# A change to a kernel

A Trainium2 kernel in Tile. Each change is traced through the code before it is run; then its result is given, and at the end why.

## The inputs

From the reference program:

~~~python
kernel_name = 'mk_macaron_d2_jaxref_r8_c251b0'
~~~

The reference program's inputs, by name, type and shape:

~~~text
L0_attn_hidden_states: float32 [4, 512, 128]
L0_attn_wq: float32 [128, 1024]
L0_attn_wk: float32 [128, 1024]
L0_attn_wv: float32 [128, 1024]
L0_attn_wo: float32 [1024, 128]
L0_attn_rel_emb: float32 [32, 16]
L0_ffn_W_r: float32 [128, 128]
L0_ffn_W_k: float32 [128, 128]
L0_ffn_W_v: float32 [128, 128]
L0_ffn_mu_r: float32 [128]
L0_ffn_mu_k: float32 [128]
L1_attn_Wz: float32 [128, 128]
L1_attn_bz: float32 [128]
L1_attn_Wh: float32 [128, 128]
L1_attn_bh: float32 [128]
L1_attn_gamma: float32 [128]
L1_attn_beta: float32 [128]
L1_ffn_wqkv: float32 [2, 128, 1536]
L1_ffn_q_scale: float32 [2, 64]
L1_ffn_k_scale: float32 [2, 64]
L1_ffn_wo: float32 [2, 512, 128]
L1_ffn_ln_g: float32 [2, 128]
L1_ffn_ln_b: float32 [2, 128]
L1_ffn_w1: float32 [2, 128, 682]
L1_ffn_b1: float32 [2, 682]
L1_ffn_w2: float32 [2, 341, 128]
L1_ffn_b2: float32 [2, 128]
~~~

## The kernel

This version passes the check below.

~~~python
from contextlib import ExitStack
import concourse.bass as bass
import concourse.tile as tile
from concourse import mybir
from concourse._compat import with_exitstack
FP = mybir.dt.float32
AF = mybir.ActivationFunctionType
ALU = mybir.AluOpType
AX = mybir.AxisListType
PSUM = bass.MemoryType.PSUM
DRAM = bass.MemoryType.DRAM
P = 128
B, T, D = 4, 512, 128
NT = T // P
EPS = 1e-5
H0, DK = 16, 64
NB, MAXD = 32, 128
NPAIR0 = H0 // 2
NREL = 2 * T - 1
WW = 2 * T - P
DEPTH, H1, DH, WIN = 2, 8, 64, 64
INNER = H1 * DH
HID = 341
NHC = 3
KEYS = WIN + P
QK_SCALE = 8.0
NEG = -1.0e30
BIG = 3.0e38
V_MUR, V_MUK, V_BZ, V_BH = 0, 1, 2, 3
V_LNG, V_LNB, V_B1A, V_B1G = 4, 6, 8, 14
NVEC = 20
R_GAMMA, R_BETA, R_B2, R_QK = 0, 128, 256, 512
NROW = R_QK + DEPTH * 2 * 2 * DH
@with_exitstack
def tile_macaron(ctx: ExitStack, tc: tile.TileContext, i: dict, out: bass.AP):
    nc = tc.nc
    const = ctx.enter_context(tc.tile_pool(name="const", bufs=1))
    psA = ctx.enter_context(tc.tile_pool(name="psA", bufs=2, space=PSUM))
    psT = ctx.enter_context(tc.tile_pool(name="psT", bufs=2, space=PSUM))
    psO = ctx.enter_context(tc.tile_pool(name="psO", bufs=2, space=PSUM))
    small = ctx.enter_context(tc.tile_pool(name="small", bufs=4))
    dram = ctx.enter_context(tc.tile_pool(name="dram", bufs=1, space=DRAM))
    def cload(name, shape, src, eng=None):
        t = const.tile(shape, FP, tag=name, name=name)
        (eng or nc.sync).dma_start(out=t, in_=src)
        return t
    x = const.tile([P, B, NT, D], FP, tag="x", name="x")
    for b in range(B):
        nc.sync.dma_start(out=x[:, b], in_=i["x"][b].rearrange("(n p) d -> p n d", p=P))
    ident = cload("ident", [P, P], i["ident"], nc.scalar)
    vecs = cload("vecs", [P, NVEC], i["vecs"], nc.scalar)
    w_r = cload("w_r", [D, D], i["L0_ffn_W_r"], nc.scalar)
    w_k = cload("w_k", [D, D], i["L0_ffn_W_k"], nc.scalar)
    w_v = cload("w_v", [D, D], i["L0_ffn_W_v"], nc.scalar)
    eps = const.tile([P, 1], FP, tag="eps", name="eps")
    nc.gpsimd.memset(eps, EPS)
    def vec(col, n=P):
        return vecs[:n, col : col + 1]
    def layernorm(src, dst):
        st = small.tile([P, NT, nc.vector.BN_STATS_DIM], FP, tag="st", name="st")
        mv = small.tile([P, NT, nc.vector.BN_AGGR_DIM], FP, tag="mv", name="mv")
        for t in range(NT):
            nc.vector.bn_stats(st[:, t, :], src[:, t, :])
            nc.vector.bn_aggr(mv[:, t, :], st[:, t, :])
        rstd = small.tile([P, NT], FP, tag="rstd", name="rstd")
        nc.scalar.activation(rstd, mv[:, :, 1], AF.Sqrt, bias=eps)
        nc.vector.reciprocal(rstd, rstd)
        for t in range(NT):
            nc.vector.tensor_scalar(
                dst[:, t, :], src[:, t, :], mv[:, t, 0:1], rstd[:, t : t + 1], ALU.subtract, ALU.mult
            )
    def transposed(src):
        pt = psT.tile([P, T], FP, tag="T", name="pt")
        for t in range(NT):
            nc.tensor.transpose(pt[:, t * P : (t + 1) * P], src[:, t, :], ident)
        return pt
    def rwkv(pool, b):
        xb = x[:, b]
        y = pool.tile([P, NT, D], FP, tag="y", name="y")
        layernorm(xb, y)
        pt = transposed(y)
        yT = pool.tile([P, T + 1], FP, tag="yT", name="yT")
        nc.gpsimd.memset(yT[:, 0:1], 0.0)
        nc.scalar.copy(yT[:, 1:], pt)
        diff = pool.tile([P, T], FP, tag="diff", name="diff")
        nc.gpsimd.tensor_tensor(diff, yT[:, 1:], yT[:, :T], ALU.subtract)
        xr = pool.tile([P, T], FP, tag="xr", name="xr")
        nc.vector.scalar_tensor_tensor(xr, diff, vec(V_MUR), yT[:, :T], ALU.mult, ALU.add)
        xk = pool.tile([P, T], FP, tag="xk", name="xk")
        nc.vector.scalar_tensor_tensor(xk, diff, vec(V_MUK), yT[:, :T], ALU.mult, ALU.add)
        pk = psO.tile([P, T], FP, tag="O", name="pk")
        nc.tensor.matmul(pk, lhsT=w_k, rhs=xk, start=True, stop=True)
        kr = pool.tile([P, T], FP, tag="kr", name="kr")
        nc.scalar.activation(kr, pk, AF.Relu)
        ka = pool.tile([P, T], FP, tag="ka", name="ka")
        nc.gpsimd.tensor_tensor(ka, kr, kr, ALU.mult)
        pr = psA.tile([P, 2, T], FP, tag="A", name="pr")
        for t in range(NT):
            s = slice(t * P, (t + 1) * P)
            nc.tensor.matmul(pr[:, 0, s], lhsT=xr[:, s], rhs=w_r, start=True, stop=True)
        for t in range(NT):
            s = slice(t * P, (t + 1) * P)
            nc.tensor.matmul(pr[:, 1, s], lhsT=ka[:, s], rhs=w_v, start=True, stop=True)
        r = pool.tile([P, T], FP, tag="r", name="r")
        nc.scalar.activation(r, pr[:, 0, :], AF.Sigmoid)
        m = pool.tile([P, T], FP, tag="m", name="m")
        nc.vector.tensor_tensor(m, pr[:, 1, :], r, ALU.mult)
        xf = xb.rearrange("p n d -> p (n d)")
        nc.vector.scalar_tensor_tensor(xf, m, 0.5, xf, ALU.mult, ALU.add)
    def attention(pool, w, b, bias):
        wq, wk, wv, wo = w
        xb = x[:, b]
        y = pool.tile([P, NT, D], FP, tag="y", name="y", bufs=1)
        layernorm(xb, y)
        pt = transposed(y)
        yT = pool.tile([P, T], FP, tag="yT", name="yT")
        nc.scalar.copy(yT, pt)
        v = pool.tile([P, NT, H0 * DK], FP, tag="v", name="v", bufs=1)
        for t in range(NT):
            pv = psA.tile([P, 2, T], FP, tag="A", name="pv")
            for g in range(2):
                nc.tensor.matmul(
                    pv[:, g, :], lhsT=yT[:, t * P : (t + 1) * P], rhs=wv[:, g * T : (g + 1) * T],
                    start=True, stop=True,
                )
            nc.scalar.copy(v[:, t, :], pv.rearrange("p g c -> p (g c)"))
        oT = pool.tile([P, NPAIR0, T], FP, tag="oT", name="oT", bufs=1)
        for pr in range(NPAIR0):
            c = slice(pr * P, (pr + 1) * P)
            pqk = psA.tile([P, 2, T], FP, tag="A", name="pqk")
            nc.tensor.matmul(pqk[:, 0, :], lhsT=wq[:, c], rhs=yT, start=True, stop=True)
            nc.tensor.matmul(pqk[:, 1, :], lhsT=wk[:, c], rhs=yT, start=True, stop=True)
            qkT = pool.tile([P, 2, T], FP, tag="qkT", name="qkT")
            nc.vector.tensor_copy(qkT[:, 0, :], pqk[:, 0, :])
            nc.scalar.copy(qkT[:, 1, :], pqk[:, 1, :])
            pT = [pool.tile([P, NT, T], FP, tag="pT", name="pT", bufs=3) for _ in range(2)]
            for q in range(NT):
                sc = psA.tile([P, 2, T], FP, tag="A", name="sc")
                for j in range(2):
                    hp = slice(j * DK, (j + 1) * DK)
                    nc.tensor.matmul(
                        sc[:, j, :], lhsT=qkT[hp, 0, q * P : (q + 1) * P], rhs=qkT[hp, 1, :],
                        start=True, stop=True,
                    )
                e = pool.tile([P, 2, T], FP, tag="e", name="e", bufs=3)
                nmx = small.tile([P, 2], FP, tag="nmx", name="nmx")
                sm = small.tile([P, 2], FP, tag="sm", name="sm")
                off = T - P - q * P
                for j in range(2):
                    nc.vector.tensor_tensor_reduce(
                        out=e[:, j, :], in0=sc[:, j, :], in1=bias[:, 2 * pr + j, off : off + T],
                        scale=-1.0, scalar=BIG, op0=ALU.add, op1=ALU.min, accum_out=nmx[:, j : j + 1],
                    )
                    nc.scalar.activation(
                        e[:, j, :], e[:, j, :], AF.Exp, bias=nmx[:, j : j + 1], scale=-1.0,
                        accum_out=sm[:, j : j + 1],
                    )
                nc.vector.reciprocal(sm, sm)
                nc.gpsimd.tensor_tensor(e, e, sm.unsqueeze(2).to_broadcast([P, 2, T]), ALU.mult)
                for j in range(2):
                    ptp = psT.tile([P, NT, P], FP, tag="T", name="ptp")
                    for k in range(NT):
                        nc.tensor.transpose(ptp[:, k, :], e[:, j, k * P : (k + 1) * P], ident)
                    dst = pT[j][:, :, q * P : (q + 1) * P]
                    if j == 0:
                        nc.vector.tensor_copy(dst, ptp)
                    else:
                        nc.scalar.copy(dst, ptp)
            po = psO.tile([P, T], FP, tag="O", name="po")
            for j in range(2):
                h = 2 * pr + j
                for k in range(NT):
                    nc.tensor.matmul(
                        po[j * DK : (j + 1) * DK, :], lhsT=v[:, k, h * DK : (h + 1) * DK],
                        rhs=pT[j][:, k, :], start=(k == 0), stop=(k == NT - 1),
                    )
            nc.vector.tensor_copy(oT[:, pr, :], po)
        pj = psO.tile([P, NT, D], FP, tag="O", name="pj")
        for t in range(NT):
            for pr in range(NPAIR0):
                nc.tensor.matmul(
                    pj[:, t, :], lhsT=oT[:, pr, t * P : (t + 1) * P], rhs=wo[:, pr, :],
                    start=(pr == 0), stop=(pr == NPAIR0 - 1),
                )
        nc.vector.tensor_tensor(xb, pj, xb, ALU.add)
    def local_layer(pool, l, xin):
        wqkv, wo, w1, w2 = wqkv_sb[l], wo1_sb[l], w1_sb[l], w2_sb[l]
        cs, sn = cos_sb[l], sin_sb[l]
        pt = transposed(xin)
        hT = pool.tile([P, WIN + T], FP, tag="hT", name="hT")
        nc.gpsimd.memset(hT[:, 0 : WIN + 1], 0.0)
        nc.scalar.copy(hT[0:64, WIN:], pt[0:64, :])
        nc.vector.tensor_copy(hT[64:128, WIN + 1 :], pt[64:128, : T - 1])
        qk = pool.tile([P, NT, 2 * INNER], FP, tag="qk", name="qk", bufs=1)
        ss = small.tile([P, NT, 2 * H1], FP, tag="ss", name="ss")
        for t in range(NT):
            pq = psA.tile([P, 2, INNER], FP, tag="A", name="pq")
            for g in range(2):
                nc.tensor.matmul(
                    pq[:, g, :], lhsT=hT[:, WIN + t * P : WIN + (t + 1) * P],
                    rhs=wqkv[:, g * INNER : (g + 1) * INNER], start=True, stop=True,
                )
            pqf = pq.rearrange("p g c -> p (g c)")
            nc.vector.tensor_copy(qk[:, t, :], pqf)
            sq = pool.tile([P, 2 * INNER], FP, tag="w", name="sq")
            nc.scalar.activation(sq, pqf, AF.Square)
            nc.vector.tensor_reduce(
                ss[:, t, :], sq.rearrange("p (h d) -> p h d", d=DH), AX.X, ALU.add
            )
        nc.vector.tensor_scalar(ss, ss, 1e-24, None, ALU.max)
        rn = small.tile([P, NT, 2 * H1], FP, tag="rn", name="rn")
        nc.scalar.activation(rn, ss, AF.Sqrt)
        nc.vector.reciprocal(rn, rn)
        v = pool.tile([P, NT + 1, INNER], FP, tag="v", name="v")
        for t in range(NT + 1):
            n = P if t < NT else WIN
            pv = psO.tile([P, INNER], FP, tag="O", name="pv")
            nc.tensor.matmul(
                pv[:n, :], lhsT=hT[:, t * P : t * P + n], rhs=wqkv[:, 2 * INNER :],
                start=True, stop=True,
            )
            nc.scalar.copy(v[:n, t, :], pv[:n, :])
        qT = pool.tile([P, H1 // 2, T], FP, tag="qT", name="qT")
        kT = pool.tile([P, H1 // 2, WIN + T], FP, tag="kT", name="kT")
        nc.gpsimd.memset(kT[:, :, 0:WIN], 0.0)
        for t in range(NT):
            a = qk[:, t, :].rearrange("p (h d) -> p h d", d=DH)
            nc.gpsimd.tensor_tensor(
                a, a, rn[:, t, :].unsqueeze(2).to_broadcast([P, 2 * H1, DH]), ALU.mult
            )
            u = pool.tile([P, 2 * INNER], FP, tag="u", name="u")
            w = pool.tile([P, 2 * INNER], FP, tag="w", name="w")
            a4 = qk[:, t, :].rearrange("p (g h d) -> p g h d", g=2, d=DH)
            u4 = u.rearrange("p (g h d) -> p g h d", g=2, d=DH)
            w4 = w.rearrange("p (g h d) -> p g h d", g=2, d=DH)
            half = DH // 2
            ct = cs[:, t].unsqueeze(2).to_broadcast([P, 2, H1, DH])
            st = sn[:, t].unsqueeze(2).to_broadcast([P, 2, H1, DH])
            nc.vector.tensor_tensor(u4, a4, ct, ALU.mult)
            nc.gpsimd.tensor_tensor(w4[..., :half], a4[..., half:], st[..., :half], ALU.mult)
            nc.gpsimd.tensor_tensor(w4[..., half:], a4[..., :half], st[..., half:], ALU.mult)
            nc.vector.tensor_tensor(u, u, w, ALU.add)
            for g in range(2):
                ptp = psT.tile([P, H1 // 2, P], FP, tag="T", name="ptp")
                for pr in range(H1 // 2):
                    c = g * INNER + pr * P
                    nc.tensor.transpose(ptp[:, pr, :], u[:, c : c + P], ident)
                if g == 0:
                    nc.scalar.copy(qT[:, :, t * P : (t + 1) * P], ptp)
                else:
                    nc.vector.tensor_copy(kT[:, :, WIN + t * P : WIN + (t + 1) * P], ptp)
        x1 = pool.tile([P, NT, D], FP, tag="x1", name="x1")
        for t in range(NT):
            e = pool.tile([P, H1, KEYS], FP, tag="e", name="e", bufs=3)
            nmx = small.tile([P, H1], FP, tag="nmx1", name="nmx")
            sm = small.tile([P, H1], FP, tag="sm1", name="sm")
            mask = mask_sb[:, 0 if t == 0 else 1, :]
            for r in range(2):
                sc = psA.tile([P, 2, 2, T // 2], FP, tag="A", name="sc")
                for pp in range(2):
                    for j in range(2):
                        pr = 2 * r + pp
                        hp = slice(j * DH, (j + 1) * DH)
                        nc.tensor.matmul(
                            sc[:, j, pp, :KEYS], lhsT=qT[hp, pr, t * P : (t + 1) * P],
                            rhs=kT[hp, pr, t * P : t * P + KEYS], start=True, stop=True,
                        )
                for pp in range(2):
                    for j in range(2):
                        h = 2 * (2 * r + pp) + j
                        nc.vector.tensor_tensor_reduce(
                            out=e[:, h, :], in0=sc[:, j, pp, :KEYS], in1=mask, scale=-1.0, scalar=BIG,
                            op0=ALU.add, op1=ALU.min, accum_out=nmx[:, h : h + 1],
                        )
                        nc.scalar.activation(
                            e[:, h, :], e[:, h, :], AF.Exp, bias=nmx[:, h : h + 1], scale=-1.0,
                            accum_out=sm[:, h : h + 1],
                        )
            nc.vector.reciprocal(sm, sm)
            nc.gpsimd.tensor_tensor(e, e, sm.unsqueeze(2).to_broadcast([P, H1, KEYS]), ALU.mult)
            po = psO.tile([P, H1 // 2, P], FP, tag="O", name="po")
            for r in range(2):
                pt1 = psT.tile([P, 4, P], FP, tag="T", name="pt1")
                pt2 = psT.tile([P, 4, P], FP, tag="T", name="pt2")
                for hh in range(4):
                    h = 4 * r + hh
                    nc.tensor.transpose(pt1[:, hh, :], e[:, h, 0:P], ident)
                    nc.tensor.transpose(pt2[:WIN, hh, :], e[:, h, P:KEYS], ident)
                e1 = pool.tile([P, 4, P], FP, tag="e1", name="e1")
                e2 = pool.tile([WIN, 4, P], FP, tag="e2", name="e2")
                nc.scalar.copy(e1, pt1)
                nc.vector.tensor_copy(e2, pt2[:WIN])
                for hh in range(4):
                    h = 4 * r + hh
                    o = po[(h % 2) * DH : (h % 2 + 1) * DH, h // 2, :]
                    c = slice(h * DH, (h + 1) * DH)
                    nc.tensor.matmul(o, lhsT=v[:, t, c], rhs=e1[:, hh, :], start=True, stop=False)
                    nc.tensor.matmul(o, lhsT=v[:WIN, t + 1, c], rhs=e2[:, hh, :], start=False, stop=True)
            oT = pool.tile([P, H1 // 2, P], FP, tag="oT", name="oT")
            nc.scalar.copy(oT, po)
            pj = psO.tile([P, D], FP, tag="O", name="pj")
            for pr in range(H1 // 2):
                nc.tensor.matmul(
                    pj, lhsT=oT[:, pr, :], rhs=wo[:, pr, :], start=(pr == 0), stop=(pr == H1 // 2 - 1)
                )
            nc.vector.tensor_tensor(x1[:, t, :], pj, xin[:, t, :], ALU.add)
        ps = psO.tile([P, NT, D // 2], FP, tag="O", name="ps")
        nc.tensor.matmul(ps, lhsT=shift_sb[:, 0, :], rhs=x1[:, :, D // 2 :], start=True, stop=False)
        nc.tensor.matmul(
            ps[:, 1:, :], lhsT=shift_sb[:, 1, :], rhs=x1[:, : NT - 1, D // 2 :], start=False, stop=True
        )
        hs = pool.tile([P, NT, D], FP, tag="hs", name="hs")
        nc.gpsimd.tensor_copy(hs[:, :, : D // 2], x1[:, :, : D // 2])
        nc.scalar.copy(hs[:, :, D // 2 :], ps)
        layernorm(hs, hs)
        pt = transposed(hs)
        hn = pool.tile([P, T], FP, tag="hn", name="hn")
        nc.vector.tensor_scalar(hn, pt, vec(V_LNG + l), vec(V_LNB + l), ALU.mult, ALU.add)
        hid = pool.tile([P, NHC, T], FP, tag="hid", name="hid", bufs=1)
        for c in range(NHC):
            n = min(P, HID - c * P)
            pag = psA.tile([P, 2, T], FP, tag="A", name="pag")
            for g in range(2):
                c0 = g * HID + c * P
                nc.tensor.matmul(pag[:n, g, :], lhsT=w1[:, c0 : c0 + n], rhs=hn, start=True, stop=True)
            ge = pool.tile([P, T], FP, tag="ge", name="ge")
            nc.scalar.activation(ge[:n], pag[:n, 1, :], AF.Gelu, bias=vec(V_B1G + l * NHC + c, n))
            nc.vector.scalar_tensor_tensor(
                hid[:n, c, :], pag[:n, 0, :], vec(V_B1A + l * NHC + c, n), ge[:n], ALU.add, ALU.mult
            )
        pf = psO.tile([P, NT, D], FP, tag="O", name="pf")
        for t in range(NT):
            for c in range(NHC):
                n = min(P, HID - c * P)
                nc.tensor.matmul(
                    pf[:, t, :], lhsT=hid[:n, c, t * P : (t + 1) * P], rhs=w2[:n, c, :],
                    start=(c == 0), stop=(c == NHC - 1),
                )
        b2 = rows[:, R_B2 + l * D : R_B2 + (l + 1) * D].unsqueeze(1).to_broadcast([P, NT, D])
        nc.gpsimd.tensor_tensor(x1, x1, b2, ALU.add)
        x2 = pool.tile([P, NT, D], FP, tag="x2", name="x2")
        nc.vector.tensor_tensor(x2, pf, x1, ALU.add)
        return x2
    def local_stage(b):
        xb = x[:, b]
        y = lpool.tile([P, NT, D], FP, tag="y", name="y")
        layernorm(xb, y)
        for l in range(DEPTH):
            y = local_layer(lpool, l, y)
        nc.vector.scalar_tensor_tensor(xb, y, 0.5, xb, ALU.mult, ALU.add)
    def recurrence(pool, b):
        xb = x[:, b]
        y = pool.tile([P, NT, D], FP, tag="y", name="y")
        layernorm(xb, y)
        pt = transposed(y)
        yT = pool.tile([P, T], FP, tag="yT", name="yT")
        nc.scalar.copy(yT, pt)
        pzh = psA.tile([P, 2, T], FP, tag="A", name="pzh")
        nc.tensor.matmul(pzh[:, 0, :], lhsT=w_z, rhs=yT, start=True, stop=True)
        nc.tensor.matmul(pzh[:, 1, :], lhsT=w_h, rhs=yT, start=True, stop=True)
        co = pool.tile([P, T], FP, tag="co", name="co")
        nc.scalar.activation(co, pzh[:, 0, :], AF.Sigmoid, bias=nbz, scale=-1.0)
        z = pool.tile([P, T], FP, tag="z", name="z")
        nc.scalar.activation(z, pzh[:, 0, :], AF.Sigmoid, bias=vec(V_BZ))
        sg = pool.tile([P, T], FP, tag="sg", name="sg")
        nc.scalar.activation(sg, pzh[:, 1, :], AF.Sigmoid, bias=vec(V_BH))
        ra = pool.tile([P, T], FP, tag="ra", name="ra")
        nc.vector.tensor_scalar(ra, pzh[:, 1, :], vec(V_BH), 0.0, ALU.add, ALU.max)
        nc.vector.scalar_tensor_tensor(ra, sg, 0.5, ra, ALU.min, ALU.add)
        nc.gpsimd.tensor_tensor(z, z, ra, ALU.mult)
        hT = pool.tile([P, T], FP, tag="hT", name="hT")
        nc.vector.tensor_tensor_scan(hT, co, z, 0.0, ALU.mult, ALU.add)
        pn = psT.tile([P, NT, D], FP, tag="T", name="pn")
        for t in range(NT):
            nc.tensor.transpose(pn[:, t, :], hT[:, t * P : (t + 1) * P], ident)
        hn = pool.tile([P, NT, D], FP, tag="hn", name="hn")
        nc.scalar.copy(hn, pn)
        layernorm(hn, hn)
        gamma = rows[:, R_GAMMA : R_GAMMA + D].unsqueeze(1).to_broadcast([P, NT, D])
        beta = rows[:, R_BETA : R_BETA + D].unsqueeze(1).to_broadcast([P, NT, D])
        nc.gpsimd.tensor_tensor(y, y, beta, ALU.add)
        nc.gpsimd.tensor_tensor(hn, hn, gamma, ALU.mult)
        nc.vector.tensor_tensor(hn, hn, y, ALU.add)
        nc.vector.tensor_tensor(xb, xb, hn, ALU.add)
    with tc.tile_pool(name="l0w", bufs=1) as l0w:
        w0 = []
        for n in ("wq", "wk", "wv"):
            t = l0w.tile([D, H0 * DK], FP, tag=n, name=n)
            nc.sync.dma_start(out=t, in_=i["L0_attn_" + n])
            w0.append(t)
        t = l0w.tile([P, NPAIR0, D], FP, tag="wo", name="wo")
        nc.sync.dma_start(out=t, in_=i["L0_attn_wo"].rearrange("(c p) d -> p c d", p=P))
        w0.append(t)
        tdram = dram.tile([H0, NREL], FP, tag="tdram", name="tdram")
        with tc.tile_pool(name="rel", bufs=1) as rpool:
            rel = rpool.tile([NB, H0], FP, tag="rel", name="rel")
            nc.scalar.dma_start(out=rel, in_=i["L0_attn_rel_emb"])
            onehot = rpool.tile([NB, NREL], FP, tag="onehot", name="onehot")
            nc.scalar.dma_start(out=onehot, in_=i["onehot"])
            trow = rpool.tile([H0, NREL], FP, tag="trow", name="trow")
            prel = psA.tile([P, 2, T], FP, tag="A", name="prel")
            nc.tensor.matmul(prel[:H0, 0, :], lhsT=rel, rhs=onehot[:, :T], start=True, stop=True)
            nc.tensor.matmul(prel[:H0, 1, : T - 1], lhsT=rel, rhs=onehot[:, T:], start=True, stop=True)
            nc.scalar.copy(trow[:, :T], prel[:H0, 0, :])
            nc.scalar.copy(trow[:, T:], prel[:H0, 1, : T - 1])
            nc.sync.dma_start(out=tdram, in_=trow)
        rows = const.tile([P, NROW], FP, tag="rows", name="rows")
        nc.scalar.dma_start(out=rows, in_=i["rows"].partition_broadcast(P))
        wqkv_sb, wo1_sb, w1_sb, w2_sb, cos_sb, sin_sb = [], [], [], [], [], []
        for l in range(DEPTH):
            wqkv_sb.append(cload(f"wqkv{l}", [D, 3 * INNER], i["L1_ffn_wqkv"][l]))
            wo1_sb.append(
                cload(f"wo{l}", [P, H1 // 2, D], i["L1_ffn_wo"][l].rearrange("(c p) d -> p c d", p=P))
            )
            w1_sb.append(cload(f"w1{l}", [D, 2 * HID], i["L1_ffn_w1"][l]))
            t = const.tile([P, NHC, D], FP, tag=f"w2{l}", name=f"w2{l}")
            nf = HID // P
            nc.sync.dma_start(
                out=t[:, :nf, :], in_=i["L1_ffn_w2"][l, : nf * P].rearrange("(c p) d -> p c d", p=P)
            )
            nc.sync.dma_start(out=t[: HID - nf * P, nf, :], in_=i["L1_ffn_w2"][l, nf * P :])
            w2_sb.append(t)
            cos_sb.append(cload(f"cos{l}", [P, NT, 2, DH], i["cos"], nc.scalar))
            sin_sb.append(cload(f"sin{l}", [P, NT, 2, DH], i["sin"], nc.scalar))
        shift_sb = cload("shift", [P, 2, P], i["shift"], nc.scalar)
        mask_sb = cload("mask", [P, 2, KEYS], i["mask"], nc.scalar)
        w_z = cload("w_z", [D, D], i["L1_attn_Wz"], nc.scalar)
        w_h = cload("w_h", [D, D], i["L1_attn_Wh"], nc.scalar)
        with tc.tile_pool(name="rwkv1", bufs=2) as pool:
            for b in range(B):
                rwkv(pool, b)
        nbz = const.tile([P, 1], FP, tag="nbz", name="nbz")
        nc.vector.tensor_scalar(nbz, vec(V_BZ), -1.0, None, ALU.mult)
        for l in range(DEPTH):
            for tab, which in ((cos_sb[l], 0), (sin_sb[l], 1)):
                c0 = R_QK + (2 * l + which) * 2 * DH
                sc = rows[:, c0 : c0 + 2 * DH].unsqueeze(1).to_broadcast([P, NT, 2 * DH])
                tf = tab.rearrange("p n g d -> p n (g d)")
                nc.gpsimd.tensor_tensor(tf, tf, sc, ALU.mult)
        with tc.tile_pool(name="bias", bufs=1) as bpool:
            bias = bpool.tile([P, H0, WW], FP, tag="bias", name="bias")
            with tc.tile_pool(name="shear", bufs=3) as pool:
                flip = pool.tile([P, P], FP, tag="flip", name="flip", bufs=1)
                nc.scalar.dma_start(out=flip, in_=i["flip"])
                for h in range(H0):
                    u = pool.tile([P, WW], FP, tag="u", name="u")
                    nc.sync.dma_start(
                        out=u, in_=bass.AP(tdram.tensor, tdram.offset + h * NREL, [[1, P], [1, WW]])
                    )
                    pu = psA.tile([P, 2, T], FP, tag="A", name="pu")
                    for g in range(2):
                        s = slice(g * WW // 2, (g + 1) * WW // 2)
                        nc.tensor.matmul(
                            pu[:, g, : WW // 2], lhsT=flip, rhs=u[:, s], start=True, stop=True
                        )
                    nc.scalar.copy(
                        bias[:, h, :].rearrange("p (g c) -> p g c", g=2), pu[:, :, : WW // 2]
                    )
            with tc.tile_pool(name="attn", bufs=2) as pool:
                for b in range(B):
                    attention(pool, w0, b, bias)
    with tc.tile_pool(name="rwkv2", bufs=2) as pool:
        for b in range(B):
            rwkv(pool, b)
    with tc.tile_pool(name="local1", bufs=2) as lpool:
        for b in range(B):
            local_stage(b)
    with tc.tile_pool(name="recur", bufs=2) as pool:
        for b in range(B):
            recurrence(pool, b)
    with tc.tile_pool(name="local2", bufs=2) as lpool:
        for b in range(B):
            local_stage(b)
            nc.sync.dma_start(out=out[b].rearrange("(n p) d -> p n d", p=P), in_=x[:, b])
def _constants():
    import numpy as np
    f4 = np.float32
    ident = np.eye(P, dtype=f4)
    flip = np.ascontiguousarray(ident[::-1])
    shift = np.zeros((P, 2, P), f4)
    shift[np.arange(P - 1), 0, np.arange(1, P)] = 1.0
    shift[P - 1, 1, 0] = 1.0
    rel = np.arange(-(T - 1), T)
    far = np.abs(rel)
    start = np.array([8, 12, 16, 23, 32, 46, 64, 91])
    bucket = np.where(far < 8, far, 7 + (far[:, None] >= start).sum(1)) + np.where(rel > 0, NB // 2, 0)
    onehot = (np.arange(NB)[:, None] == bucket).astype(f4)
    p, c = np.arange(P)[:, None], np.arange(KEYS)[None, :]
    seen = (c >= p) & (c <= p + WIN)
    mask = np.stack([seen & (c >= WIN), seen], axis=1)
    mask = np.where(mask, f4(0.0), f4(NEG)).astype(f4)
    half = np.arange(0, DH, 2, dtype=f4)
    inv = (f4(1.0) / f4(10000.0) ** (half / f4(DH))).astype(f4)
    t = np.arange(T, dtype=f4)
    freqs = (t[:, None] * inv[None, :]).astype(f4).astype(np.float64)
    base = ((half + f4(0.4 * DH)) / f4(1.4 * DH)).astype(np.float64)
    scale = base[None, :] ** (((t - T // 2) / f4(WIN // 2)).astype(np.float64)[:, None])
    def table(a, signed):
        q, k = QK_SCALE * a * scale, a / scale
        both = np.stack([np.concatenate([-v if signed else v, v], axis=1) for v in (q, k)], axis=1)
        return np.ascontiguousarray(both.reshape(NT, P, 2, DH).transpose(1, 0, 2, 3).astype(f4))
    return {
        "ident": ident, "flip": flip, "shift": shift, "onehot": onehot, "mask": mask,
        "cos": table(np.cos(freqs), False), "sin": table(np.sin(freqs), True),
    }
_WEIGHTS = [
    "L0_attn_wq", "L0_attn_wk", "L0_attn_wv", "L0_attn_wo", "L0_attn_rel_emb",
    "L1_attn_Wz", "L1_attn_Wh", "L1_ffn_wqkv", "L1_ffn_wo", "L1_ffn_w1", "L1_ffn_w2",
]
def _packed(inputs):
    import numpy as np
    vecs = np.zeros((P, NVEC), np.float32)
    vecs[:, V_MUR], vecs[:, V_MUK] = inputs["L0_ffn_mu_r"], inputs["L0_ffn_mu_k"]
    vecs[:, V_BZ], vecs[:, V_BH] = inputs["L1_attn_bz"], inputs["L1_attn_bh"]
    for l in range(DEPTH):
        vecs[:, V_LNG + l], vecs[:, V_LNB + l] = inputs["L1_ffn_ln_g"][l], inputs["L1_ffn_ln_b"][l]
        for c in range(NHC):
            n = min(P, HID - c * P)
            b1 = inputs["L1_ffn_b1"][l]
            vecs[:n, V_B1A + l * NHC + c] = b1[c * P : c * P + n]
            vecs[:n, V_B1G + l * NHC + c] = b1[HID + c * P : HID + c * P + n]
    parts = [inputs["L1_attn_gamma"], inputs["L1_attn_beta"], *inputs["L1_ffn_b2"]]
    for l in range(DEPTH):
        q, k = inputs["L1_ffn_q_scale"][l], inputs["L1_ffn_k_scale"][l]
        half = DH // 2
        parts += [q, k, q[half:], q[:half], k[half:], k[:half]]
    return {"vecs": vecs, "rows": np.concatenate(parts).astype(np.float32)}
def kernel(**inputs):
    import numpy as _np
    import concourse.bacc as _bacc
    import concourse.tile as _tile
    from concourse import mybir as _mybir
    from concourse.bass_utils import run_bass_kernel_spmd as _run
    inputs = {k: _np.asarray(v) for k, v in inputs.items()}
    sent = {"x": inputs["L0_attn_hidden_states"]}
    sent |= {k: inputs[k] for k in _WEIGHTS} | _packed(inputs) | _constants()
    sent |= {k: inputs[k].T for k in ("L0_ffn_W_r", "L0_ffn_W_k", "L0_ffn_W_v")}
    nc = _bacc.Bacc("TRN2", target_bir_lowering=False, num_devices=1)
    arrays, args = {}, {}
    for name, a in sent.items():
        a = _np.ascontiguousarray(a)
        arrays[f"in_{name}_dram"] = a
        args[name] = nc.dram_tensor(
            f"in_{name}_dram", a.shape, _mybir.dt.from_np(a.dtype), kind="ExternalInput"
        ).ap()
    out = nc.dram_tensor("out_0_dram", (B, T, D), FP, kind="ExternalOutput").ap()
    with _tile.TileContext(nc) as tc:
        tile_macaron(tc, args, out)
    r = _run(nc, [arrays], core_ids=[0])
    return r.results[0]["out_0_dram"]
~~~

## The check

Each version is built for the chip and then run in the instruction-level simulator with its race detector on. The run must end, and the outputs must be finite and agree with the reference within bounds. A version can fail by a data race, a semaphore race, a deadlock, NaN or inf, wrong values, a read of memory that it has not written, or a refusal by the build. The simulator fills memory that was never written with NaN and refuses most reads of bytes that still belong to an earlier tile. Tile gives a tile its slot at its first write; tiles of one tag take their slots in the order in which the code first writes them, while other ready work may be reordered; a deadlock over slots is found when the kernel is built.

## Change 1, to the kernel above

~~~diff
--- before.py
+++ after.py
@@ -107,82 +107,159 @@
         nc.vector.tensor_tensor(m, pr[:, 1, :], r, ALU.mult)
         xf = xb.rearrange("p n d -> p (n d)")
         nc.vector.scalar_tensor_tensor(xf, m, 0.5, xf, ALU.mult, ALU.add)
-    def attention(pool, w, b, bias):
+    def pe(ins):
+        return tc.keep_in_program_order(ins)
+    def attention(pool, w, tdram):
+        AHEAD = 3
         wq, wk, wv, wo = w
-        xb = x[:, b]
-        y = pool.tile([P, NT, D], FP, tag="y", name="y", bufs=1)
-        layernorm(xb, y)
-        pt = transposed(y)
-        yT = pool.tile([P, T], FP, tag="yT", name="yT")
-        nc.scalar.copy(yT, pt)
-        v = pool.tile([P, NT, H0 * DK], FP, tag="v", name="v", bufs=1)
-        for t in range(NT):
-            pv = psA.tile([P, 2, T], FP, tag="A", name="pv")
+        units = [(pr, b) for pr in range(NPAIR0) for b in range(B)]
+        yTs, oTs, biases, qkTs, vs, es, pTs = {}, {}, {}, {}, {}, {}, {}
+        flip = pool.tile([P, P], FP, tag="flip", name="flip", bufs=1)
+        nc.scalar.dma_start(out=flip, in_=i["flip"])
+        def prepare(b):
+            y = pool.tile([P, NT, D], FP, tag="y", name="y")
+            layernorm(x[:, b], y)
+            pt = psT.tile([P, T], FP, tag="T", name="pt")
+            for t in range(NT):
+                pe(nc.tensor.transpose(pt[:, t * P : (t + 1) * P], y[:, t, :], ident))
+            yTs[b] = pool.tile([P, T], FP, tag=f"yT{b}", name="yT", bufs=1)
+            nc.scalar.copy(yTs[b], pt)
+            oTs[b] = pool.tile([P, NPAIR0, T], FP, tag=f"oT{b}", name="oT", bufs=1)
+        def shear_load(pr):
+            us = []
+            for j in range(2):
+                u = pool.tile([P, WW], FP, tag="u", name="u", bufs=4)
+                nc.sync.dma_start(
+                    out=u,
+                    in_=bass.AP(tdram.tensor, tdram.offset + (2 * pr + j) * NREL, [[1, P], [1, WW]]),
+                )
+                us.append(u)
+            return us
+        def shear(pr, j, u):
+            if j == 0:
+                biases[pr] = pool.tile([P, 2, WW], FP, tag="bias", name="bias")
+            pu = psA.tile([P, 2, T], FP, tag="A", name="pu")
             for g in range(2):
-                nc.tensor.matmul(
-                    pv[:, g, :], lhsT=yT[:, t * P : (t + 1) * P], rhs=wv[:, g * T : (g + 1) * T],
-                    start=True, stop=True,
-                )
-            nc.scalar.copy(v[:, t, :], pv.rearrange("p g c -> p (g c)"))
-        oT = pool.tile([P, NPAIR0, T], FP, tag="oT", name="oT", bufs=1)
-        for pr in range(NPAIR0):
+                s = slice(g * WW // 2, (g + 1) * WW // 2)
+                pe(nc.tensor.matmul(pu[:, g, : WW // 2], lhsT=flip, rhs=u[:, s], start=True, stop=True))
+            nc.scalar.copy(
+                biases[pr][:, j, :].rearrange("p (g c) -> p g c", g=2), pu[:, :, : WW // 2]
+            )
+        def project(n):
+            pr, b = units[n]
             c = slice(pr * P, (pr + 1) * P)
             pqk = psA.tile([P, 2, T], FP, tag="A", name="pqk")
-            nc.tensor.matmul(pqk[:, 0, :], lhsT=wq[:, c], rhs=yT, start=True, stop=True)
-            nc.tensor.matmul(pqk[:, 1, :], lhsT=wk[:, c], rhs=yT, start=True, stop=True)
-            qkT = pool.tile([P, 2, T], FP, tag="qkT", name="qkT")
-            nc.vector.tensor_copy(qkT[:, 0, :], pqk[:, 0, :])
-            nc.scalar.copy(qkT[:, 1, :], pqk[:, 1, :])
-            pT = [pool.tile([P, NT, T], FP, tag="pT", name="pT", bufs=3) for _ in range(2)]
-            for q in range(NT):
-                sc = psA.tile([P, 2, T], FP, tag="A", name="sc")
+            pe(nc.tensor.matmul(pqk[:, 0, :], lhsT=wq[:, c], rhs=yTs[b], start=True, stop=True))
+            pe(nc.tensor.matmul(pqk[:, 1, :], lhsT=wk[:, c], rhs=yTs[b], start=True, stop=True))
+            qkTs[n] = pool.tile([P, 2, T], FP, tag="qkT", name="qkT")
+            nc.vector.tensor_copy(qkTs[n][:, 0, :], pqk[:, 0, :])
+            nc.scalar.copy(qkTs[n][:, 1, :], pqk[:, 1, :])
+        def values(n):
+            pr, b = units[n]
+            pv = psO.tile([P, NT, P], FP, tag="O", name="pv")
+            for t in range(NT):
+                pe(nc.tensor.matmul(
+                    pv[:, t, :], lhsT=yTs[b][:, t * P : (t + 1) * P], rhs=wv[:, pr * P : (pr + 1) * P],
+                    start=True, stop=True,
+                ))
+            vs[n] = pool.tile([P, NT, P], FP, tag="v", name="v", bufs=3)
+            nc.scalar.copy(vs[n], pv)
+        def scores(s):
+            n, q = divmod(s, NT)
+            pr, b = units[n]
+            qkT, bias = qkTs[n], biases[pr]
+            sc = psA.tile([P, 2, T], FP, tag="A", name="sc")
+            for j in range(2):
+                hp = slice(j * DK, (j + 1) * DK)
+                pe(nc.tensor.matmul(
+                    sc[:, j, :], lhsT=qkT[hp, 0, q * P : (q + 1) * P], rhs=qkT[hp, 1, :],
+                    start=True, stop=True,
+                ))
+            e = pool.tile([P, 2, T], FP, tag="e", name="e", bufs=AHEAD + 1)
+            nmx = small.tile([P, 2], FP, tag="nmx", name="nmx")
+            sm = small.tile([P, 2], FP, tag="sm", name="sm")
+            off = T - P - q * P
+            for j in range(2):
+                nc.vector.tensor_tensor_reduce(
+                    out=e[:, j, :], in0=sc[:, j, :], in1=bias[:, j, off : off + T],
+                    scale=-1.0, scalar=BIG, op0=ALU.add, op1=ALU.min, accum_out=nmx[:, j : j + 1],
+                )
+                nc.scalar.activation(
+                    e[:, j, :], e[:, j, :], AF.Exp, bias=nmx[:, j : j + 1], scale=-1.0,
+                    accum_out=sm[:, j : j + 1],
+                )
+            nc.vector.reciprocal(sm, sm)
+            nc.gpsimd.tensor_tensor(e, e, sm.unsqueeze(2).to_broadcast([P, 2, T]), ALU.mult)
+            es[s] = e
+        def turn(s):
+            n, q = divmod(s, NT)
+            e, hf = es.pop(s), q // 2
+            if q % 2 == 0:
+                pTs[n, hf] = pool.tile([P, 2, NT, 2 * P], FP, tag="pT", name="pT", bufs=2)
+            for j in range(2):
+                ptp = psT.tile([P, NT, P], FP, tag="T", name="ptp")
+                for k in range(NT):
+                    pe(nc.tensor.transpose(ptp[:, k, :], e[:, j, k * P : (k + 1) * P], ident))
+                dst = pTs[n, hf][:, j, :, (q % 2) * P : (q % 2 + 1) * P]
+                if j == 0:
+                    nc.vector.tensor_copy(dst, ptp)
+                else:
+                    nc.scalar.copy(dst, ptp)
+        def weigh(n, hf):
+            pr, b = units[n]
+            pT = pTs.pop((n, hf))
+            po = psO.tile([P, 2 * P], FP, tag="O", name="po")
+            for k in range(NT):
                 for j in range(2):
-                    hp = slice(j * DK, (j + 1) * DK)
-                    nc.tensor.matmul(
-                        sc[:, j, :], lhsT=qkT[hp, 0, q * P : (q + 1) * P], rhs=qkT[hp, 1, :],
-                        start=True, stop=True,
-                    )
-                e = pool.tile([P, 2, T], FP, tag="e", name="e", bufs=3)
-                nmx = small.tile([P, 2], FP, tag="nmx", name="nmx")
-                sm = small.tile([P, 2], FP, tag="sm", name="sm")
-                off = T - P - q * P
-                for j in range(2):
-                    nc.vector.tensor_tensor_reduce(
-                        out=e[:, j, :], in0=sc[:, j, :], in1=bias[:, 2 * pr + j, off : off + T],
-                        scale=-1.0, scalar=BIG, op0=ALU.add, op1=ALU.min, accum_out=nmx[:, j : j + 1],
-                    )
-                    nc.scalar.activation(
-                        e[:, j, :], e[:, j, :], AF.Exp, bias=nmx[:, j : j + 1], scale=-1.0,
-                        accum_out=sm[:, j : j + 1],
-                    )
-                nc.vector.reciprocal(sm, sm)
-                nc.gpsimd.tensor_tensor(e, e, sm.unsqueeze(2).to_broadcast([P, 2, T]), ALU.mult)
-                for j in range(2):
-                    ptp = psT.tile([P, NT, P], FP, tag="T", name="ptp")
-                    for k in range(NT):
-                        nc.tensor.transpose(ptp[:, k, :], e[:, j, k * P : (k + 1) * P], ident)
-                    dst = pT[j][:, :, q * P : (q + 1) * P]
-                    if j == 0:
-                        nc.vector.tensor_copy(dst, ptp)
-                    else:
-                        nc.scalar.copy(dst, ptp)
-            po = psO.tile([P, T], FP, tag="O", name="po")
-            for j in range(2):
-                h = 2 * pr + j
-                for k in range(NT):
-                    nc.tensor.matmul(
-                        po[j * DK : (j + 1) * DK, :], lhsT=v[:, k, h * DK : (h + 1) * DK],
-                        rhs=pT[j][:, k, :], start=(k == 0), stop=(k == NT - 1),
-                    )
-            nc.vector.tensor_copy(oT[:, pr, :], po)
-        pj = psO.tile([P, NT, D], FP, tag="O", name="pj")
-        for t in range(NT):
-            for pr in range(NPAIR0):
-                nc.tensor.matmul(
-                    pj[:, t, :], lhsT=oT[:, pr, t * P : (t + 1) * P], rhs=wo[:, pr, :],
-                    start=(pr == 0), stop=(pr == NPAIR0 - 1),
-                )
-        nc.vector.tensor_tensor(xb, pj, xb, ALU.add)
+                    pe(nc.tensor.matmul(
+                        po[j * DK : (j + 1) * DK, :], lhsT=vs[n][:, k, j * DK : (j + 1) * DK],
+                        rhs=pT[:, j, k, :], start=(k == 0), stop=(k == NT - 1),
+                    ))
+            nc.vector.tensor_copy(oTs[b][:, pr, hf * 2 * P : (hf + 1) * 2 * P], po)
+        def finish(b):
+            pj = psO.tile([P, NT, D], FP, tag="O", name="pj")
+            for t in range(NT):
+                for pr in range(NPAIR0):
+                    pe(nc.tensor.matmul(
+                        pj[:, t, :], lhsT=oTs[b][:, pr, t * P : (t + 1) * P], rhs=wo[:, pr, :],
+                        start=(pr == 0), stop=(pr == NPAIR0 - 1),
+                    ))
+            nc.vector.tensor_tensor(x[:, b], pj, x[:, b], ALU.add)
+        us = shear_load(0)
+        for j in range(2):
+            shear(0, j, us[j])
+        us = shear_load(1)
+        prepare(0)
+        project(0)
+        values(0)
+        for s in range(AHEAD):
+            scores(s)
+        for s in range(len(units) * NT):
+            n, q = divmod(s, NT)
+            pr, b = units[n]
+            more = n + 1 < len(units)
+            if q == 0 and more:
+                if n < B - 1:
+                    prepare(n + 1)
+                project(n + 1)
+            if s + AHEAD < len(units) * NT:
+                scores(s + AHEAD)
+            turn(s)
+            if q == 0 and n > 0:
+                weigh(n - 1, 1)
+                if n - 1 >= len(units) - B:
+                    finish(units[n - 1][1])
+            if q == 1 and b == B - 2 and pr + 1 < NPAIR0:
+                shear(pr + 1, 0, us[0])
+            if q == 3 and b == B - 2 and pr + 1 < NPAIR0:
+                shear(pr + 1, 1, us[1])
+                us = shear_load(pr + 2) if pr + 2 < NPAIR0 else None
+            if q == 2:
+                weigh(n, 0)
+                if more:
+                    values(n + 1)
+        weigh(len(units) - 1, 1)
+        finish(B - 1)
     def local_layer(pool, l, xin):
         wqkv, wo, w1, w2 = wqkv_sb[l], wo1_sb[l], w1_sb[l], w2_sb[l]
         cs, sn = cos_sb[l], sin_sb[l]
@@ -437,28 +514,8 @@
                 sc = rows[:, c0 : c0 + 2 * DH].unsqueeze(1).to_broadcast([P, NT, 2 * DH])
                 tf = tab.rearrange("p n g d -> p n (g d)")
                 nc.gpsimd.tensor_tensor(tf, tf, sc, ALU.mult)
-        with tc.tile_pool(name="bias", bufs=1) as bpool:
-            bias = bpool.tile([P, H0, WW], FP, tag="bias", name="bias")
-            with tc.tile_pool(name="shear", bufs=3) as pool:
-                flip = pool.tile([P, P], FP, tag="flip", name="flip", bufs=1)
-                nc.scalar.dma_start(out=flip, in_=i["flip"])
-                for h in range(H0):
-                    u = pool.tile([P, WW], FP, tag="u", name="u")
-                    nc.sync.dma_start(
-                        out=u, in_=bass.AP(tdram.tensor, tdram.offset + h * NREL, [[1, P], [1, WW]])
-                    )
-                    pu = psA.tile([P, 2, T], FP, tag="A", name="pu")
-                    for g in range(2):
-                        s = slice(g * WW // 2, (g + 1) * WW // 2)
-                        nc.tensor.matmul(
-                            pu[:, g, : WW // 2], lhsT=flip, rhs=u[:, s], start=True, stop=True
-                        )
-                    nc.scalar.copy(
-                        bias[:, h, :].rearrange("p (g c) -> p g c", g=2), pu[:, :, : WW // 2]
-                    )
-            with tc.tile_pool(name="attn", bufs=2) as pool:
-                for b in range(B):
-                    attention(pool, w0, b, bias)
+        with tc.tile_pool(name="attn", bufs=2) as pool:
+            attention(pool, w0, tdram)
     with tc.tile_pool(name="rwkv2", bufs=2) as pool:
         for b in range(B):
             rwkv(pool, b)
~~~

### Trace

1. The diff, hunk by hunk.
 - New helper `pe(ins)` passes a TensorE instruction to `tc.keep_in_program_order`.
 - `attention(pool, w, tdram)` is rebuilt as a pipeline over 32 units `(pr, b)`, with 128 steps and AHEAD=3. In `pool` the SBUF tags are `flip`, `y`, `yT0..3`, `oT0..3`, `u`, `bias`, `qkT`, `v`, `e` and `pT`. PSUM tags stay A, T and O.
 - `pT` becomes half a unit, [P,2,NT,2*P]; `v` becomes one pair, [P,NT,P]; `bias` becomes one pair, [P,2,WW]. `weigh` puts k outside and j inside.
 - The call site drops the pools `bias` and `shear` and leaves one pool `attn` with bufs=2, inside `l0w`.

2. Indices of the pipeline. At s=0: n=0, q=0, so `prepare(1)`, `project(1)`, `scores(3)`, `turn(0)`. `project(1)` reads `yTs[1]`, written by `prepare(1)` just before. At n=2, `prepare(3)` runs; at n=3 none does, and all four yT exist. Middle step s=64: n=16, pr=4, b=0; `project(17)`, `scores(67)` (unit 16, q=3), `turn(64)`, `weigh(15,1)`. Last step s=127: no scores, `turn(127)`, then `weigh(31,1)` and `finish(3)`. `finish` for b=0,1,2 runs at n=29,30,31 after `weigh(n-1,1)`, so all eight pairs and both halves of oT are written. The dictionary reads all have writers.

3. Does any tag starve under the forced PE order?
 - `e`: `scores(s+3)` takes its slot before `turn(s)` frees one; live are s..s+3, four tiles against bufs=4.
 - `qkT`: `project(n+1)` comes when unit n still owes q=3, and unit n-1 scored its last tile at s=4(n-1). Two live, two slots.
 - `pT`: at q=0 the new half 0 stands beside (n-1,1); (n-1,0) was read at q=2 of n-1. At q=2 half 1 stands beside (n,0), since (n-1,1) was read at q=0. Two slots suffice.
 - `v`: n and n+1 live after q=2, bufs=3. `u`: two loads of two, with the next pair loaded only after the two shears; four slots.
 No slot waits on an instruction placed behind its own writer.

4. Bias lifetime. Pair pr+1 is sheared at b=2, q=1 and q=3. Its first score is requested at b=3, q=1 (s+3 = q 0 of the next pair). Pair pr-1 was last scored in the preceding group of units, so its slot is free at the shear. For pr=0, `us` holds pair 1 from `shear_load(1)`; for pr=6, `us` becomes None after use and pr=7 never reads it. The largest address within a row of tdram is 127+895=1022, inside NREL=1023. Closed by `biases[pr][:, j, :]` being written for both j before that score.

5. PSUM. A is 4096 bytes × 2 = four banks, T two banks, O two banks: eight. `sc[:, 0]` and `sc[:, 1]` fill different banks, so the two row tiles (partitions 0-63 and 64-127) do not share one. In `weigh` the groups interleave in one bank: k=0,j=0 starts on partitions 0-63, then k=0,j=1 starts on 64-127. Would the second start wipe the first group's bits? The Trainium skill's PSUM page confines the clear to the bank × 32-partition quadrants written; these are quadrants 0-1 and 2-3. No loss. Row width is 256 fp32, 1 KiB, within a bank.

6. Operands. `vs[n][:, k, j*DK:...]` is K=128, M=64; the moving `pT[:, j, k, :]` has 256 columns in [P,2,NT,2*P]. The destination slice `(q%2)*P` fills both column halves before `weigh(n,0)` at q=2 and `weigh(n,1)` after q=3. GpSimd still touches only SBUF (`e`, `sm`). Legal.

7. Space. The old bias tensor (57344) is gone, but four oT now live together. In bytes per partition, pool `attn`:
 - flip 512; y 2×2048=4096; yT0..3 4×2048=8192.
 - oT0..3: 8×512×4=16384 each, 65536.
 - u 4×3584=14336; bias 2×7168=14336; qkT 2×4096=8192.
 - v 3×2048=6144; e 4×4096=16384; pT 2×8192=16384.
 Sum 154112.

8. What stands underneath. `const`: x 8192, ident 512, vecs 80, w_r/w_k/w_v 1536, eps 4, rows 4096, wqkv 12288, wo0/1 4096, w1 5456, w2 3072, cos and sin 8192, shift 1024, mask 1536, w_z/w_h 1024, nbz 4: 51112. `small` with four buffers: st 384, mv 128, rstd 64, nmx 32, sm 32, ss 1024, rn 1024, nmx1 128, sm1 128: 2944 before padding. `l0w`: 3×4096+4096=16384, still open because the attn pool is nested in it.
 Total 154112+51112+2944+16384 = 224552.

9. Against the limit. The Trainium skill's SBUF page gives 224 KiB active per partition on trn2, less 16 KiB of DMA descriptor scratch: about 208 KiB, roughly 212992 bytes. The total exceeds that by 11560. Is the sum method off? The same count for the passing code gives attn 2048+4096+16384+16384+8192+24576+12288=83968, plus bias 57344, plus 70440 underneath: 211752, under 212992 by 1240. The largest later stage, local, counts 154112 with 51112+2944 and no l0w: 208168, also under. Both passing peaks fit the 208 KiB figure.

10. Could lifetime rescue it? `oTs[b]` is written from pair 0 and read at `finish`, so all four live through the loop. Weights of `const` (wqkv, w1, w2, cos, sin) are loaded before and read after. Dropping the local-only small tags (2304) leaves 222248, still over. Only if the 16 KiB scratch were not reserved (no DMA here is issued from GpSimd) would 224552 fit under 229376. The printed lines do not lift the reservation.

11. Remaining place: `pe` depends on `keep_in_program_order`, whose body is not shown; its return value is never used by the kernel.

12. Weighing. Slot order, bias reuse and the interleaved PSUM groups close. The single fault found is the SBUF sum, 11560 bytes over the usable 208 KiB, which would be met when the attn pool is placed, before anything runs. The forecast is a refusal by the build for lack of space; the doubt left is whether the scratch is reserved in this build.

Verdict before the run: the build refuses it (chance of passing: 27 in 100).

### Result

The version was refused by the build.

~~~text
ValueError: Not enough space for pool "attn" with 150.5 kb per partition, max_allocated=0 in MemoryType.SB. There was 138.6875 kb per partition left
  Pool allocated at kernel.py:517
  line 605, in kernel: tile_macaron(tc, args, out)
~~~

## Trying a fix

Steps 7 to 9 found it: their 154112 bytes are the message's 150.5 kb for pool "attn". The 138.6875 kb left are 142016 bytes, so 12096 must go. Pair 0 of each `oT` can hold `y`; `u` and `v` need only two slots each.

~~~diff
--- before.py
+++ after.py
@@ -118,5 +118,6 @@
         nc.scalar.dma_start(out=flip, in_=i["flip"])
         def prepare(b):
-            y = pool.tile([P, NT, D], FP, tag="y", name="y")
+            oTs[b] = pool.tile([P, NPAIR0, T], FP, tag=f"oT{b}", name="oT", bufs=1)
+            y = oTs[b][:, 0, :].rearrange("p (n d) -> p n d", d=D)
             layernorm(x[:, b], y)
             pt = psT.tile([P, T], FP, tag="T", name="pt")
@@ -125,9 +126,8 @@
             yTs[b] = pool.tile([P, T], FP, tag=f"yT{b}", name="yT", bufs=1)
             nc.scalar.copy(yTs[b], pt)
-            oTs[b] = pool.tile([P, NPAIR0, T], FP, tag=f"oT{b}", name="oT", bufs=1)
         def shear_load(pr):
             us = []
             for j in range(2):
-                u = pool.tile([P, WW], FP, tag="u", name="u", bufs=4)
+                u = pool.tile([P, WW], FP, tag="u", name="u", bufs=2)
                 nc.sync.dma_start(
                     out=u,
@@ -163,5 +163,5 @@
                     start=True, stop=True,
                 ))
-            vs[n] = pool.tile([P, NT, P], FP, tag="v", name="v", bufs=3)
+            vs[n] = pool.tile([P, NT, P], FP, tag="v", name="v", bufs=2)
             nc.scalar.copy(vs[n], pv)
         def scores(s):
~~~

The patch saves 4096 bytes of `y`, 7168 of `u` and 2048 of `v`: the pool falls to 140800 bytes, 1216 under the limit. Each `shear_load` follows both shears of its predecessor, and `values(n + 1)` follows `weigh(n - 1, 1)`. `weigh` overwrites `y` only after its transposes, a dependency that Tile tracks. The doubt left is what the refusal hid, above all `keep_in_program_order`; it weighs less than the closed sums. Chance of passing: 87 in 100.

The patched version passed the check.

The pass confirms that the pool fits once `y` lies in `oTs[b][:, 0, :]` and `u` and `v` have two slots. The patch cures the fault for the check; it was not run on a chip. It gives up slack: the next pair's `u` loads wait for the current shears, and writing `v` waits for `weigh(n - 1, 1)`. No hunk was tested alone. `AHEAD = 2` would free another 4096 bytes, at the cost of one step of lookahead.

## Why change 1 failed

The deciding rule is in the message: a pool must fit the space left when it is allocated. Most of the growth comes from walking pairs outside batches, so all four `oT` live until `finish(b)`: that adds 49152 bytes. The `u` and `bias` tiles, now inside `attn`, add 28672. Before the change one batch ran at a time with a single `oT`, and `attn` plus the `bias` table took 141312 bytes, which fitted. Dropping that table of 57344 bytes does not pay for an `attn` that grew by 70144.

On a chip. The build refuses this version, so no program exists and nothing reaches a chip.

The trace in hindsight. Steps 7 to 9 decided it. Step 9 is false in "exceeds that by 11560", and so is step 12 in "11560 bytes over": the message's figures give 12096. Step 9 is also false in "under 212992 by 1240": 142016 less 57344 and 83968 leaves 704. These figures rest on step 8's total of unpadded sizes, 70440 underneath; a limit of about 212,800 with 142016 left implies about 70,800. The doubt in steps 10 and 12 about the 16 KiB scratch is settled: 70440 plus 142016 come to 212456, far from 229376. Step 11 rested on the unprinted body of `keep_in_program_order`; the refusal did not test it, but the patched version passed with every `pe` call in place.

To carry over. When a loop is reordered so that per-batch tiles live across all batches, add up every tag times its bufs in bytes, plus the pools still open around it, against 208 KiB less tile padding, even if a large buffer was removed.
